# A change to a kernel

A Trainium2 kernel in raw Bass. Each change is traced through the code before it is run; then its result is given, and at the end why.

## The inputs

From the reference program:

~~~python
kernel_name = 'mk_prb_d1_jaxref_r4_85c1eb'
~~~

The reference program's inputs, by name, type and shape:

~~~text
L0_attn_x: float32 [4, 512, 512]
L0_attn_w_in: float32 [512, 2320]
L0_attn_conv_w: float32 [1280, 4]
L0_attn_conv_b: float32 [1280]
L0_attn_dt_bias: float32 [16]
L0_attn_A_log: float32 [16]
L0_attn_D: float32 [16]
L0_attn_norm_w: float32 [1024]
L0_attn_w_out: float32 [1024, 512]
L0_ffn_W1: float32 [2048, 512]
L0_ffn_W2: float32 [512, 2048]
L0_ffn_W3: float32 [2048, 512]
~~~

## The kernel

This version passes the check below. Parts that the changes do not touch are left out, as marked.

~~~python
import numpy as np
import concourse.bass as bass
from concourse import mybir
from contextlib import ExitStack
FP32, FP16, BF16, I32 = mybir.dt.float32, mybir.dt.float16, mybir.dt.bfloat16, mybir.dt.int32
ALU, ACT, AX = mybir.AluOpType, mybir.ActivationFunctionType, mybir.AxisListType
P = 128
NB, L, D = 4, 512, 512
KD = D // P
E, NH, HD, NS = 1024, 16, 64, 128
QE = E // P
CONV = E + 2 * NS
MC, MZ = CONV // P, E // P
TAPS = 4
NC = L // P
HF = 2048
JF = HF // P
EPS = 1e-5
HID = 2.0 ** -24
XS = 1024.0
NT = MC + MZ + 2 * JF
PARTS, W2R = 5, 4
AHEAD = 3
FREE_BANK = 3
DT = 2 * E + 2 * NS
B_TILE, C_TILE = QE, QE + 1
CONV_ORDER = [B_TILE, C_TILE] + list(range(QE))
G0 = 4
N_FRONT = MC + MZ
G1_PIECES = ((4, 8), (8, 12), (12, 16), (16, 18))
RING = (("1", 0), ("3", 0), ("1", 1), ("3", 1), ("1", 2), ("3", 2), ("1", 3), ("3", 3))
NRING = 5
RING_AT = {key: n for n, key in enumerate(RING)}
KC = 4
RAWS = 6
RAW_LEAD = 8
FIRST = ("B G1Q C C0 G1S C1 Z0 DT C2 KA0 Z1 KA1 C3 Z2 K0 SUM KA2 C4 Z3 K1 KA3 C5 Z4 K2 C6 Z5 K3 KS WOL C7 E0 Z6 Z7 "
         "F0 F1 F2 F3 A0").split()
SPLITS = {0: (3,), 3: (4, 5, 6)}
FRONT = "CZCCZCZCZCZCPCZCZCPZ"
FIRST_AT = ([("WOQ", q, q // 2 + 1) for q in range(8)] + [("WOS", 0, 6)] +
            [("WOH", q, at) for q, at in enumerate((7, 7, 8, 8, 9, 10, 11, 12))] +
            [("XL", 0, 15), ("HL", 0, 28), ("W2S", 0, 29)] +
            [("F", m, at) for m, at in enumerate((2, 4, 6, 8, 10, 12, 14, 16, 18, 20, 22, 24), 4)] +
            [("H", j, 30 + j) for j in range(JF)])
STEP_FIRST = {"T": (3, 8, 17, 26), "E": (None, 7, 14, 22), "X": (4, 11, 18, 29), "Y": (7, 14, 22, 32), "N": (9, 16, 24, 34), "Q": (9, 16, 24, 34),
              "V": (11, 18, 26, 36), "W": (14, 20, 28, 38)}
PREP_FIRST = {"LN": 28}
STEP_AT = {
    "T": (3, 7, 17, 26),
    "X": (3, 11, 18, 29),
    "S": (6, 12, 20, 27),
    "R": (8, 16, 24, 35),
    "E": (None, 6, 14, 22),
    "Y": (6, 14, 22, 32),
    "N": (8, 16, 24, 34),
    "Q": (8, 16, 24, 34),
    "V": (10, 18, 26, 36),
    "W": (12, 20, 28, 38),
}
PREP_AT = {"LN": 35, "XT": 40, "DT": 41, "SUM": 48}
def first_front():
    tokens = []
    for t in FIRST:
        head = t if t in ("G1S", "G1Q", "KS") or not t[-1].isdigit() else t[:-1]
        i = 0 if head == t else int(t[-1])
        tokens.append(("C", B_TILE) if t == "B" else ("C", C_TILE) if t == "C" else (head, i))
    return tokens
# ... lines 69 to 91 left out
    for at, _, item in sorted(steps):
# ... lines 93 to 96 left out
WEIGHTS, EVICTED = ("C", "Z", "A", "U"), ("C", "Z", "A", "U", "H")
SCHEDULES = [make_schedule(b) for b in range(NB)]
STREAMS = [[key for key in s if key[0] in WEIGHTS] for s in SCHEDULES]
POS = [{key: n for n, key in enumerate(s)} for s in STREAMS]
LAST = SCHEDULES[NB - 1]
assert all(s == STREAMS[1] for s in STREAMS[1:])
def make_evictions():
    order = [(b, key) for b, s in enumerate(SCHEDULES) for key in s if key[0] in EVICTED]
    return {k: n for n, k in enumerate(order)}
EVICTION = make_evictions()
def make_banks(b):
    users = [key for key in SCHEDULES[b] if key[0] in WEIGHTS + ("F",)]
    return {key: ((4 + n, None) if n < 2 else ((n - 2) % 3, users[n - 3] if n >= 5 else None))
            for n, key in enumerate(users)}
BANKS = [make_banks(b) for b in range(NB)]
def make_tanhs(b):
    stream, keys = STREAMS[b], []
    for n, key in enumerate(stream):
        keys += [key] * (key[0] in "ZA") + [stream[n - 1]] * (n > 0 and stream[n - 1][0] == "C")
    return keys
TANH_KEYS = [make_tanhs(b) for b in range(NB)]
TANH = [{key: n for n, key in enumerate(keys)} for keys in TANH_KEYS]
NTANH = len(TANH[0])
C_ORDER = {i: n for n, i in enumerate(CONV_ORDER)}
def splits_at(p):
    if p < max(SPLITS):
        return SPLITS.get(p, ())
    return SPLITS.get(p, (p + AHEAD,) if p + AHEAD < NT else ())
class Signal:
    def __init__(self, sem, per_batch, start):
        self.sem, self.per_batch, self.start = sem, per_batch, start
    def at(self, nb, i):
        assert nb * self.per_batch + self.start + i >= 0
        return nb * self.per_batch + (self.start + i + 1)
class Steps:
    def __init__(self, sem):
        self.sem, self.n = sem, 0
    def step(self, ins):
        ins.then_inc(self.sem, 1)
        self.n += 1
        return self.n
def build(nc, x, w_in, w_dt, w1, w3, w2, w_out, conv_w, conv_b, dt_bias, a_log, d_cols, norm_w, consts, out):
    w2_mid = nc.dram_tensor("w2_mid", (P, JF, D), FP32, kind="Internal").ap()
    w2_parts = nc.dram_tensor("w2_parts", (JF, P, 2 * D), FP16, kind="Internal").ap()
    w_parts = nc.dram_tensor("w_parts", (NT, P, 2 * KD * P), FP16, kind="Internal").ap()
    cs_rows = nc.dram_tensor("cs_rows", (NB, NC, NH, P), FP32, kind="Internal").ap()
    ecs_rows = nc.dram_tensor("ecs_rows", (NB, NC, NH, P), FP32, kind="Internal").ap()
    ctx = ExitStack()
    with ctx:
        def sb(name, shape, dt=FP32):
            return ctx.enter_context(nc.sbuf_tensor(name, shape, dt))
        def sem(name):
            return ctx.enter_context(nc.semaphore(name))
# ... lines 150 to 158 left out
        dtb, nega, dcol, nw = sb("dtb", [P, NH]), sb("nega", [P, NH]), sb("dcol", [P, QE]), sb("nw", [P, QE])
# ... lines 160 to 170 left out
        used = [0]
        def view(words, dt=FP32):
            a = arena[:, used[0]:used[0] + words]
            used[0] += words
            return a if dt == FP32 else a.bitcast(dt)
        def cut(v, n):
            return v.rearrange("p (a b) -> p a b", a=n)
        def at(start, words):
            return arena[:, start:start + words]
        hid_at = used[0]
        hid_hi, hid_lo = cut(view(JF * L // 2, FP16), JF), cut(view(JF * L // 2, FP16), JF)
        XT = cut(view(MC * L), MC)
        gz = cut(view(MZ * L), MZ)
        csbc_at = used[0]
        csbc, Eb = cut(view(NH * P), NH), cut(view(NH * P), NH)
        Xdt_at = used[0]
        Xdt, Xdec, ecsb, state, t1, XD, y = (view(E) for _ in range(7))
        Bs, Gm = view(P), view(P)
# ... lines 189 to 204 left out
        w2s_at = used[0]
        w2s = [cut(view(D, FP16), 2) for _ in range(W2R)]
        xraw_at = used[0]
        xraw = cut(view(NC * D), NC)
        racc_at = used[0]
        racc = cut(view(NC * D), NC)
        xr_at = used[0]
        xr = [view(D) for _ in range(2)]
        W4 = NC * NH
        dr, de, du, dl, dm, dtv, av, cs_s, dec, tot = (view(W4) for _ in range(10))
        csT, ecsT = view(L)[0:NH, :], view(L)[0:NH, :]
        st = cut(view(NC * 6), NC)
        mv = cut(view(NC * 2), NC)
        lv, lr, lt, lm = (view(NC) for _ in range(4))
        rstd, nmr, rp1, nmr_cur, rp1_cur = (view(NC) for _ in range(5))
        assert used[0] <= arena_words
        TILE = KD * P
        CHUNK = 4 * TILE
        staged = at(hid_at, 2 * G0 * TILE + 8 * TILE).rearrange("p (n c) -> p n c", c=TILE)
# ... lines 224 to 237 left out
        def front_raw(p):
            return raw[p] if p < 2 else staged[:, p - 2, :].rearrange("p (k m) -> p k m", k=KD)
        def raw_tile(p):
            return front_raw(p) if p < N_FRONT else raws[(p - N_FRONT) % RAWS]
        ps = ctx.enter_context(nc.psum_tensor("ps", [P, 8 * L], FP32))
        def bank(i, n=1):
            return ps[:, i * L:(i + n) * L]
# ... lines 245 to 257 left out
        d_xraw, d_cst, d_csbc, d_ecsb, d_out = sem("d_xraw"), sem("d_cst"), sem("d_csbc"), sem("d_ecsb"), sem("d_out")
# ... lines 259 to 270 left out
        def signal(name, per_batch, start=0):
            signals.append(Signal(sem(name), per_batch, start))
            return signals[-1]
# ... lines 274 to 289 left out
        pe_diag = signal("pe_diag", NC, 1)
        pe_tot = signal("pe_tot", NC)
        pe_mean = signal("pe_mean", NC)
        pe_wout = signal("pe_wout", NC, 1)
        gm_ok = signal("gm_ok", NC)
        xdt_ok = signal("xdt_ok", NC)
        bs_ok = signal("bs_ok", NC)
        xd_ok = signal("xd_ok", NC)
        xdec_ok = signal("xdec_ok", NC - 1)
        emin_ok = signal("emin_ok", NC, 1)
        eexp_ok = signal("eexp_ok", NC)
        m_ok = signal("m_ok", NC)
        t1_ok = signal("t1_ok", NC - 1, 1)
        t2_ok = signal("t2_ok", NC - 1)
        state0_ok = signal("state0_ok", 1)
        sdec_ok = signal("sdec_ok", NC - 2)
        state_ok = signal("state_ok", NC - 2)
        diag_read = signal("diag_read", NC, 1)
        ygate_ok = signal("ygate_ok", NC)
        sq_ok = signal("sq_ok", NC)
# ... lines 310 to 328 left out
        sums_ok = signal("sums_ok", 1)
# ... lines 330 to 332 left out
        N_PAR = 6
        def evicted(b, key):
            return evac.at(0, EVICTION[b, key])
        def weight_tile(key):
            kind, i = key
            return w1[i] if kind == "A" else w3[i]
        def group(p):
            return IN0 if p < G0 else IN1 if p < N_FRONT else W13
        def tile_bank(b, key):
            return bank(BANKS[b][key][0])
        def out_bank(c):
            return (bank(FREE_BANK), bank(FREE_BANK)) if c < NC - 1 else (bank(5), bank(5))
        block = ctx.enter_context(nc.Block())
        def load_raw(sp, p):
            q = p - N_FRONT
            if q >= RAWS:
                sp.wait_ge(w_lo.sem, w_lo.at(0, p - RAWS))
            elif q < 2:
                sp.wait_ge(w_lo.sem, w_lo.at(0, q))
            sp.dma_start(raws[q % RAWS].rearrange("p k m -> p (k m)"), weight_tile(STREAMS[0][p])).then_inc(d_raw[q % RAWS], 16)
        def load_w2_raw(sp, k):
            sp.wait_ge(w_lo.sem, w_lo.at(0, k + 3 if k % 2 == 0 else k + 10))
            sp.dma_start(w2_pair[k].rearrange("p (n d) -> p n d", n=2),
                         w2[2 * k:2 * k + 2].rearrange("n p d -> p n d")).then_inc(d_w2r[k], 16)
        def load_h(sp, j):
            if j >= W2R:
                sp.wait_ge(h_done, j - W2R + 1)
            sp.dma_start(h_raw[j % W2R], w2_mid[:, j, :]).then_inc(d_h[j % W2R], 16)
        def store_parts(sp, p):
            sp.wait_ge(w_lo.sem, w_lo.at(0, p))
            sp.dma_start(w_parts[POS[1][STREAMS[0][p]]], parts[p % PARTS]).then_inc(d_wst[p % PARTS], 16)
        def load_parts(sp, g):
            sp.wait_ge(tile_done.sem, tile_done.at(0, g - PARTS))
            if g < NT + PARTS:
                first = POS[0][STREAMS[1][g - NT]]
                sp.wait_ge(d_wst[g % PARTS], (NT // PARTS) * 16)
                sp.wait_ge(d_wst[first % PARTS], (first // PARTS + 1) * 16)
            sp.dma_start(parts[g % PARTS], w_parts[g % NT]).then_inc(d_parts[g % PARTS], 16)
        def load_w2(sp, b, j):
            sp.wait_ge(w2_used.sem, w2_used.at(b, j - W2R))
            sp.dma_start(w2s[j % W2R], w2_parts[j].rearrange("p (a d) -> p a d", a=2)).then_inc(d_w2s[j % W2R], 16)
        def load_ring(sp, n):
            what, k = RING[n]
            if n >= NRING:
                before, kb = RING[n - NRING]
                if before == "1":
                    sp.wait_ge(k_act, kb + 1)
                else:
                    sp.wait_ge(k_pool, 4 * (kb + 1))
            src = {"1": w1, "3": w3}[what]
            sp.dma_start(ring[n % NRING].rearrange("p (n c) -> p n c", n=4),
                         src[4 * k:4 * k + 4].rearrange("n p c -> p n c")).then_inc(d_ring[n % NRING], 16)
        @block.sync
        def _(sp):
# ... lines 387 to 400 left out
            for b in range(NB):
                for kind, i in SCHEDULES[b]:
# ... lines 403 to 411 left out
                        if NT <= g < NB * NT:
                            load_parts(sp, g)
                    if kind == "K":
                        for n in range(NRING + 2 * i, min(NRING + 2 * i + 2, len(RING))):
                            load_ring(sp, n)
                    elif kind == "F":
                        sp.wait_ge(f_out_ok, i + 1)
                        sp.dma_start(w2_mid[i * 8:(i + 1) * 8].rearrange("a j d -> (a j) d"), w2m[i % 2]).then_inc(d_mid[i % 2], 16)
                    elif kind == "HL":
                        sp.wait_ge(emin_ok.sem, emin_ok.at(0, NC - 1))
                        for s in range(2):
                            sp.wait_ge(d_mid[s], 16 * (JF // 2))
                        for j in range(W2R):
                            load_h(sp, j)
                    elif kind == "H":
                        if i + W2R < JF:
                            load_h(sp, i + W2R)
                        sp.wait_ge(evac.sem, evicted(0, (kind, i)))
                        sp.dma_start(w2_parts[i].rearrange("p (a d) -> p a d", a=2), w2s[i % W2R]).then_inc(d_w2st[i % W2R], 16)
# ... lines 431 to 434 left out
                    elif kind == "XL":
                        if b == 0:
                            sp.wait_ge(wo_l, QE)
                        sp.wait_ge(pe_xt.sem, pe_xt.at(b, NC - 1))
                        sp.dma_start(xraw, x[b + 1].rearrange("(t p) d -> p t d", p=P)).then_inc(d_xraw, 16)
# ... lines 440 to 451 left out
        def three(out_ap, lhs, rhs, n):
            for i in range(n):
                for s, (a, c) in enumerate(((0, 0), (0, 1), (1, 0))):
                    ins = nc.tensor.matmul(out_ap, lhs(i, a), rhs(i, c), start=(i == 0 and s == 0),
                                           stop=(i == n - 1 and s == 2))
            return ins
        def xt_bank(nb, t):
            return bank((6, 7, 5, 6)[t] if nb == 1 else 4 + t)
        def pe_transposes(pe, nb, quarters=range(NC)):
            for t in quarters:
# ... lines 462 to 469 left out
                for k in range(KD):
                    ins = nc.tensor.transpose(xt_bank(nb, t)[:, k * P:(k + 1) * P], xraw[:, t, k * P:(k + 1) * P], ident)
                ins.then_inc(pe_xt.sem, 1)
        def pe_dt_proj(pe, nb):
            if nb == 0:
                pe.wait_ge(wdt_l, 1)
            pe.wait_ge(xl_ok.sem, xl_ok.at(nb, NC - 1))
            xs, ws = (xh, xl), (wdt_hi, wdt_lo)
            for t in range(NC):
                ins = three(bank(6)[:, t * NH:(t + 1) * NH], lambda k, a: xs[a][:, k, t * P:(t + 1) * P],
                            lambda k, c: ws[c][:, k, :], KD)
            ins.then_inc(pe_dt.sem, 1)
        def pe_cumsums(pe, nb):
            pe.wait_ge(dt_a.sem, dt_a.at(nb, 0))
            nc.tensor.matmul(bank(7)[:, 0:W4], tri_le, av, start=True, stop=True)
            nc.tensor.matmul(bank(7)[:, W4:2 * W4], tri_gt, av, start=True, stop=True)
            nc.tensor.matmul(bank(7)[:, 2 * W4:3 * W4], ones, av, start=True, stop=True).then_inc(pe_sums.sem, 1)
            for t in range(NC):
                ins = nc.tensor.matmul(bank(6)[0:NH, t * P:(t + 1) * P], av[:, t * NH:(t + 1) * NH], tri_le,
                                       start=True, stop=True)
            ins.then_inc(pe_cst.sem, 1)
        def pe_norm(pe, lo, hi, done):
            nc.tensor.matmul(bank(FREE_BANK)[:, 0:hi - lo], ones, row_sq[:, lo:hi], start=True, stop=True).then_inc(done, 1)
        @block.tensor
        def _(pe):
# ... lines 495 to 501 left out
            for b in range(NB):
# ... lines 503 to 516 left out
                def project(key):
                    p = POS[b][key]
                    if b == 0:
                        pe.wait_ge(w_lo.sem, w_lo.at(0, p))
                        if p == 0:
                            pe.wait_ge(xl_ok.sem, xl_ok.at(0, NC - 1))
                    else:
                        pe.wait_ge(d_parts[p % PARTS], ((b - 1) * (NT // PARTS) + p // PARTS + 1) * 16)
                    to = claim(key)
                    w = (part_hi[p % PARTS], part_lo[p % PARTS])
                    three(to, lambda k, a: w[a][:, k, :], lambda k, c: xs[c][:, k, :], KD).then_inc(tile_done.sem, 1)
                for kind, i in SCHEDULES[b]:
# ... lines 529 to 590 left out
                    elif kind == "S":
# ... lines 592 to 602 left out
                        if c < NC - 1:
                            pe.wait_ge(xdec_ok.sem, xdec_ok.at(b, c))
                            for h in range(2):
                                ins = nc.tensor.matmul(bank(4 + h), Bs, Xdec[:, h * L:(h + 1) * L], start=True, stop=True)
                            ins.then_inc(pe_state.sem, 1)
                    elif kind == "Y":
                        pe.wait_ge(m_ok.sem, m_ok.at(b, c))
                        if c > 0:
                            pe.wait_ge(t1_ok.sem, t1_ok.at(b, c - 1))
                        for h in range(NH):
                            r, q = HD * (h % 2), h // 2
                            ins = nc.tensor.matmul(bank(6, 2)[r:r + HD, q * P:(q + 1) * P], Xdt[:, h * HD:(h + 1) * HD],
                                                   Eb[:, h, :], start=True, stop=True)
                        ins.then_inc(pe_diag.sem, 1)
                    elif kind == "N":
                        pe.wait_ge(sq_ok.sem, sq_ok.at(b, c))
# ... lines 619 to 628 left out
                    elif kind == "W":
                        if b == 0 and c == 0:
                            pe.wait_ge(wo_l, QE)
                        pe.wait_ge(yl_ok.sem, yl_ok.at(b, c))
                        pe.wait_ge(mean_read.sem, mean_read.at(b, c))
                        ys = (yh, yl)
                        three(out_bank(c)[1], lambda q, a: ys[a][:, q, :], lambda q, d: wos[d][:, q, :], QE).then_inc(pe_wout.sem, 1)
                    elif kind == "G":
                        pe.wait_ge(hid_l.sem, hid_l.at(b, i))
# ... lines 638 to 642 left out
                        for t in (0, FREE_BANK, 1, 2):
# ... lines 644 to 647 left out
                            for s, (a, d) in enumerate(((0, 0), (0, 1), (1, 0))):
                                ins = nc.tensor.matmul(bank(t), hw[a][:, i, t * P:(t + 1) * P], w2s[i % W2R][:, d, :],
                                                       start=(i == 0 and s == 0), stop=(i == JF - 1 and s == 2),
                                                       skip_group_check=True)
                        ins.then_inc(w2_used.sem, 1)
                    elif kind == "XT":
                        pe.wait_ge(diag_read.sem, diag_read.at(b, NC - 1))
# ... lines 655 to 660 left out
        def act_xn(act, nb):
            act.wait_ge(ln_ok.sem, ln_ok.at(nb, 0))
            for t in range(NC):
                nc.scalar.activation(xraw[:, t, :], xraw[:, t, :], ACT.Identity, bias=nmr[:, t:t + 1],
                                     scale=rstd[:, t:t + 1]).then_inc(xn_ok.sem, 1)
        def act_xh(act, nb, quarters=range(NC)):
            for t in quarters:
                act.wait_ge(pe_xt.sem, pe_xt.at(nb, t))
                nc.scalar.activation(xh[:, :, t * P:(t + 1) * P], xt_bank(nb, t).rearrange("p (k n) -> p k n", k=KD),
                                     ACT.Copy, scale=XS).then_inc(xh_ok.sem, 1)
        def act_dt(act, steps, nb):
            act.wait_ge(dt_raw.sem, dt_raw.at(nb, 0))
            k = steps.step(nc.scalar.activation(de, dr, ACT.Abs))
            act.wait_ge(steps.sem, k)
            nc.scalar.activation(de, de, ACT.Exp, scale=-1.0).then_inc(dt_exp.sem, 1)
            act.wait_ge(dt_u.sem, dt_u.at(nb, 0))
            nc.scalar.activation(dl, du, ACT.Ln).then_inc(dt_ln.sem, 1)
        def act_sums(act, steps, nb):
            act.wait_ge(pe_sums.sem, pe_sums.at(nb, 0))
            nc.scalar.activation(cs_s, bank(7)[:, 0:W4], ACT.Copy)
            nc.scalar.activation(dec, bank(7)[:, W4:2 * W4], ACT.Exp)
            nc.scalar.activation(tot, bank(7)[:, 2 * W4:3 * W4], ACT.Exp).then_inc(sums_ok.sem, 1)
            act.wait_ge(pe_cst.sem, pe_cst.at(nb, 0))
            if nb > 0:
                act.wait_ge(d_cst, nb * 32)
            nc.scalar.activation(csT, bank(6)[0:NH, :], ACT.Copy).then_inc(cst_ok.sem, 1)
            nc.scalar.activation(ecsT, bank(6)[0:NH, :], ACT.Exp).then_inc(ecst_ok.sem, 1)
            act.wait_ge(cst_ok.sem, cst_ok.at(nb, 0))
            act.dma_start(cs_rows[nb].rearrange("c h l -> h c l"), csT.rearrange("h (c l) -> h c l", c=NC)).then_inc(d_cst, 16)
            act.wait_ge(ecst_ok.sem, ecst_ok.at(nb, 0))
            act.dma_start(ecs_rows[nb].rearrange("c h l -> h c l"), ecsT.rearrange("h (c l) -> h c l", c=NC)).then_inc(d_cst, 16)
        @block.scalar
        def _(act):
# ... lines 694 to 699 left out
            def square(junk, w, column, done):
                nc.scalar.activation(junk, w, ACT.Square, accum_out=row_sq[:, column:column + 1]).then_inc(done, 1)
# ... lines 702 to 712 left out
            nc.scalar.activation(xraw[:, NC - 1, :], xraw[:, NC - 1, :], ACT.Identity, bias=nmr[:, NC - 1:NC],
                                 scale=rstd[:, NC - 1:NC]).then_inc(xn_act, 1)
            def split_hi(p):
                if p < N_FRONT:
                    act.wait_ge(scale_g0 if p < G0 else scale_g1, 1)
                else:
                    act.wait_ge(d_raw[(p - N_FRONT) % RAWS], ((p - N_FRONT) // RAWS + 1) * 16)
                    act.wait_ge(scale_13, 1)
                act.wait_ge(tile_done.sem, tile_done.at(0, p - PARTS))
                if p >= PARTS:
                    act.wait_ge(d_wst[p % PARTS], (p // PARTS) * 16)
                n = group(p)
                nc.scalar.activation(part_hi[p % PARTS], raw_tile(p), ACT.Copy, scale=scl[:, n:n + 1]).then_inc(w_hi.sem, 1)
            act_xh(act, 0, (0, 1))
            split_hi(0)
            act_xh(act, 0, (2, 3))
            for p in range(1, AHEAD):
                split_hi(p)
            nc.scalar.activation(wdt_hi[:], wdt_raw, ACT.Copy, scale=scl[:, IN0:IN0 + 1]).then_inc(wdt_h, 1)
            act.wait_ge(d_par, 16 * N_PAR)
            nc.scalar.activation(nega[:], nega[:], ACT.Exp).then_inc(alog_e, 1)
            for k in range(2):
                act.wait_ge(d_g1[k], 16)
                act.wait_ge(sq_g0 if k == 0 else sq_g1, 3 if k == 0 else k)
                square(sq_act[0], staged[:, G1_PIECES[k][0] - 2:G1_PIECES[k][1] - 2, :].rearrange("p n c -> p (n c)"), SQ_G1 + k, sq_g1)
            for b in range(NB):
                def tanh_slot(key):
                    n = TANH[b][key]
                    if n < 2:
                        if b > 0:
                            act.wait_ge(evac.sem, evicted(b - 1, STREAMS[b - 1][NT - 1]))
                        return tb[n % 2]
                    kind, i = TANH_KEYS[b][n - 2]
                    if kind == "C":
                        act.wait_ge(xt_done.sem, xt_done.at(b, C_ORDER[i]))
                    else:
                        act.wait_ge(evac.sem, evicted(b, (kind, i)))
                    return tb[n % 2]
                def finish(key):
# ... lines 752 to 764 left out
                    elif kind in "ZA":
                        slot = tanh_slot(key)
                        act.wait_ge(tile_done.sem, tile_done.at(b, p))
                        nc.scalar.activation(slot, src, ACT.Tanh, scale=(f_half if kind == "Z" else f_13)[:, 0:1]).then_inc(tanh_ok.sem, 1)
                    else:
                        if i == 0:
                            act.wait_ge(w2_used.sem, w2_used.at(b, -1))
                        act.wait_ge(evac.sem, evicted(b, key))
                        nc.scalar.activation(hid_hi[:, i, :], hs[i % 2], ACT.Copy).then_inc(hid_h.sem, 1)
                    if p > 0 and STREAMS[b][p - 1][0] == "C":
                        last = STREAMS[b][p - 1]
# ... lines 776 to 778 left out
                for kind, i in SCHEDULES[b]:
# ... lines 780 to 800 left out
                    elif kind == "F":
# ... lines 802 to 809 left out
                        act.wait_ge(f_done, i + 1)
                        nc.scalar.activation(w2m[i % 2], tile_bank(0, (kind, i)), ACT.Copy).then_inc(f_out_ok, 1)
                    elif kind == "H":
                        act.wait_ge(h_done, i + 1)
# ... lines 814 to 816 left out
                        else:
                            act.wait_ge(w2_used.sem, w2_used.at(0, i - W2R))
                            act.wait_ge(d_w2st[i % W2R], 16 * (i // W2R))
                        nc.scalar.activation(w2s[i % W2R][:, 0, :], bank(4), ACT.Copy, scale=f_had[:, 0:1]).then_inc(had_hi, 1)
                    elif kind == "WOQ":
                        act.wait_ge(d_wo, 16)
# ... lines 823 to 826 left out
                    elif kind == "WOH":
                        act.wait_ge(scale_wo, 1)
                        nc.scalar.activation(wo_hi[:, i, :], wo_raw[:, i, :], ACT.Copy, scale=nws[:, i:i + 1]).then_inc(wo_h, 1)
                    elif kind == "E":
                        if b == 0 and c == 0:
                            act.wait_ge(k_pool, 4 * KC)
                            act.wait_ge(k_act, KC)
                        elif b == 1 and c == 0:
                            act.wait_ge(h_done, JF)
                        act.wait_ge(d_cst, (b + 1) * 32)
                        act.wait_ge(emin_ok.sem, emin_ok.at(b, c - 1))
                        act.dma_start(csbc.rearrange("p h l -> p (h l)"),
                                      cs_rows[b, c].rearrange("h l -> (h l)").partition_broadcast(P)).then_inc(d_csbc, 16)
                        if c > 0:
                            act.wait_ge(t1_ok.sem, t1_ok.at(b, c - 2))
                            for r in range(2):
                                act.dma_start(ecsb[HD * r:HD * r + HD, :].rearrange("p (q l) -> p q l", q=QE),
                                              ecs_rows[b, c].rearrange("(q r) l -> r q l", r=2)[r].partition_broadcast(HD)).then_inc(d_ecsb, 16)
                    elif kind == "T":
                        if b == 0 and c == 0:
                            act.wait_ge(k_sums, KC)
                        act.wait_ge(mamba_evac.sem, mamba_evac.at(b, max(c - 2, -1)))
                        act.dma_start(xr[c % 2], x[b, c * P:(c + 1) * P, :]).then_inc(d_xr[c % 2], 16)
                        act.wait_ge(pe_b.sem, pe_b.at(b, c))
                        nc.scalar.activation(Bs, bank(6)[:, 0:P], ACT.Copy).then_inc(bs_ok.sem, 1)
                    elif kind == "X":
                        act.wait_ge(emin_ok.sem, emin_ok.at(b, c))
                        nc.scalar.activation(Eb, Eb, ACT.Exp).then_inc(eexp_ok.sem, 1)
                    elif kind == "S":
                        if c == 0:
                            act.wait_ge(pe_state.sem, pe_state.at(b, 0))
                            nc.scalar.activation(state, bank(4, 2), ACT.Copy).then_inc(state0_ok.sem, 1)
                    elif kind == "Y":
                        act.wait_ge(ygate_ok.sem, ygate_ok.at(b, c))
                        nc.scalar.activation(t1, y, ACT.Square, accum_out=ssum).then_inc(sq_ok.sem, 1)
                    elif kind == "N":
                        act.wait_ge(yscl_ok.sem, yscl_ok.at(b, c))
                        act.wait_ge(pe_wout.sem, pe_wout.at(b, c - 1))
                        nc.scalar.activation(yh, y.rearrange("p (q l) -> p q l", q=QE), ACT.Copy, scale=yscl).then_inc(yh_ok.sem, 1)
                    elif kind == "LN":
                        act_xn(act, i)
# ... lines 868 to 904 left out
        def dve_xl(dve, nb, quarters=range(NC)):
            for t in quarters:
                dve.wait_ge(xh_ok.sem, xh_ok.at(nb, t))
                nc.vector.scalar_tensor_tensor(out=xl[:, :, t * P:(t + 1) * P], in0=xt_bank(nb, t).rearrange("p (k n) -> p k n", k=KD),
                                               scalar=XS, in1=xh[:, :, t * P:(t + 1) * P], op0=ALU.mult,
                                               op1=ALU.subtract).then_inc(xl_ok.sem, 1)
        def heads(v):
            return v.rearrange("p (c h) -> p c h", c=NC)
        def dve_dt(dve, steps, nb):
# ... lines 914 to 917 left out
            dve.wait_ge(dt_exp.sem, dt_exp.at(nb, 0))
            nc.vector.tensor_scalar(du, de, 1.0, None, ALU.add).then_inc(dt_u.sem, 1)
            dve.wait_ge(dt_u.sem, dt_u.at(nb, 0))
            k = steps.step(nc.vector.scalar_tensor_tensor(out=de, in0=du, scalar=-1.0, in1=de, op0=ALU.add, op1=ALU.subtract))
# ... lines 922 to 933 left out
        def _(dve):
            steps = Steps(dve_steps)
            nc.vector.memset(row_sq[:], 2.0 ** -60).then_inc(guards, 1)
            def to_scale(n, sums, op):
                v, h = total[:, n:n + 1], half[:, n:n + 1]
                k = steps.step(nc.vector.tensor_reduce(out=v, in_=sums, axis=AX.X, op=op))
                dve.wait_ge(steps.sem, k)
                k = steps.step(nc.vector.tensor_scalar(h.bitcast(I32), v.bitcast(I32), 1, 0x3F800000, ALU.logical_shift_right,
                                                       ALU.bitwise_and))
                dve.wait_ge(steps.sem, k)
                steps.step(nc.vector.tensor_scalar(scl[:, n:n + 1].bitcast(I32), h.bitcast(I32), -1, 204 << 23, ALU.mult, ALU.add))
                k = steps.step(nc.vector.tensor_scalar(inv[:, n:n + 1].bitcast(I32), h.bitcast(I32), 1, 50 << 23, ALU.mult, ALU.add))
                dve.wait_ge(steps.sem, k)
# ... lines 947 to 954 left out
            def split_lo(p):
                dve.wait_ge(w_hi.sem, w_hi.at(0, p))
                n = group(p)
                nc.vector.scalar_tensor_tensor(out=part_lo[p % PARTS], in0=raw_tile(p), scalar=scl[:, n:n + 1],
                                               in1=part_hi[p % PARTS], op0=ALU.mult, op1=ALU.subtract).then_inc(w_lo.sem, 1)
# ... lines 960 to 981 left out
            for b in range(NB):
                def silu_conv(key):
                    n = TANH[b][key]
                    dve.wait_ge(tanh_ok.sem, tanh_ok.at(b, n))
                    nc.vector.scalar_tensor_tensor(out=XT[:, key[1], :], in0=tb[n % 2], scalar=1.0,
                                                   in1=acc[C_ORDER[key[1]] % 2], op0=ALU.add,
                                                   op1=ALU.mult).then_inc(xt_done.sem, 1)
# ... lines 989 to 1027 left out
                for kind, i in SCHEDULES[b]:
# ... lines 1029 to 1064 left out
                    elif kind == "H":
                        dve.wait_ge(had_hi, i + 1)
                        nc.vector.scalar_tensor_tensor(out=w2s[i % W2R][:, 1, :], in0=bank(4), scalar=f_had[:, 0:1],
                                                       in1=w2s[i % W2R][:, 0, :], op0=ALU.mult, op1=ALU.subtract).then_inc(evac.sem, 1)
                    elif kind == "WOS":
                        dve.wait_ge(sum_wo, 1)
                        to_scale(WO, bank(FREE_BANK)[:, 0:9], ALU.add)
                        steps.step(nc.vector.tensor_copy(f_out[:], inv[:, WO:WO + 1]))
                        nc.vector.tensor_scalar(nws[:], nw[:], scl[:, WO:WO + 1], None, ALU.mult).then_inc(scale_wo, 1)
                    elif kind == "WOH":
                        dve.wait_ge(wo_h, i + 1)
                        nc.vector.scalar_tensor_tensor(out=wo_lo[:, i, :], in0=wo_raw[:, i, :], scalar=nws[:, i:i + 1],
                                                       in1=wo_hi[:, i, :], op0=ALU.mult, op1=ALU.subtract).then_inc(wo_l, 1)
                    elif kind == "T":
                        dve.wait_ge(pe_x.sem, pe_x.at(b, c))
                        nc.vector.tensor_tensor(Xdt.rearrange("p (h d) -> p h d", h=NH),
                                                bank(4, 2).rearrange("p (h d) -> p h d", h=NH),
                                                dtv[:, c * NH:(c + 1) * NH].unsqueeze(2).to_broadcast([P, NH, HD]),
                                                ALU.mult).then_inc(xdt_ok.sem, 1)
                        dve.wait_ge(pe_g.sem, pe_g.at(b, c))
                        nc.vector.tensor_tensor(Gm, bank(7)[:, 0:P], tri_le, ALU.mult).then_inc(gm_ok.sem, 1)
                    elif kind == "X":
                        dve.wait_ge(eexp_ok.sem, eexp_ok.at(b, c))
                        dve.wait_ge(gm_ok.sem, gm_ok.at(b, c))
                        nc.vector.tensor_tensor(Eb, Eb, Gm.unsqueeze(1).to_broadcast([P, NH, P]), ALU.mult).then_inc(m_ok.sem, 1)
                    elif kind == "S":
                        if c > 0:
                            dve.wait_ge(pe_off.sem, pe_off.at(b, c - 1))
                            dve.wait_ge(d_ecsb, (b * (NC - 1) + c) * 32)
                            nc.vector.tensor_tensor(t1, bank(6, 2), ecsb, ALU.mult).then_inc(t1_ok.sem, 1)
                    elif kind == "R":
                        if 0 < c < NC - 1:
                            dve.wait_ge(pe_state.sem, pe_state.at(b, c))
                            dve.wait_ge(sdec_ok.sem, sdec_ok.at(b, c - 1))
                            nc.vector.tensor_tensor(state, bank(4, 2), state, ALU.add).then_inc(state_ok.sem, 1)
                    elif kind == "Y":
                        dve.wait_ge(pe_diag.sem, pe_diag.at(b, c))
                        if c > 0:
                            dve.wait_ge(t2_ok.sem, t2_ok.at(b, c - 1))
                        else:
                            dve.wait_ge(xd_ok.sem, xd_ok.at(b, c))
                        nc.vector.tensor_tensor(y, bank(6, 2), XD, ALU.add).then_inc(diag_read.sem, 1)
                        dve.wait_ge(diag_read.sem, diag_read.at(b, c))
                        y3 = y.rearrange("p (q l) -> p q l", q=QE)
# ... lines 1109 to 1124 left out
                    elif kind == "V":
                        y3 = y.rearrange("p (q l) -> p q l", q=QE)
                        dve.wait_ge(yh_ok.sem, yh_ok.at(b, c))
                        nc.vector.scalar_tensor_tensor(out=yl, in0=y3, scalar=yscl, in1=yh, op0=ALU.mult,
                                                       op1=ALU.subtract).then_inc(yl_ok.sem, 1)
                        dve.wait_ge(pe_mean.sem, pe_mean.at(b, c))
                        nc.vector.tensor_scalar(nv, out_bank(c)[0][:, 1:2], EPS, None, ALU.add).then_inc(mean_read.sem, 1)
                        dve.wait_ge(mean_read.sem, mean_read.at(b, c))
                        rsqrt(dve, steps, nv, nr, ntmp, yhalf)
# ... lines 1134 to 1158 left out
        def _(pool):
            for b in range(NB):
                for kind, i in SCHEDULES[b]:
                    c = i
                    if kind == "U":
                        pool.wait_ge(hid_h.sem, hid_h.at(b, i))
                        nc.gpsimd.tensor_tensor(hid_lo[:, i, :], hs[i % 2], hid_hi[:, i, :], ALU.subtract).then_inc(hid_l.sem, 1)
                    elif kind == "KA":
                        n = RING_AT["3", i]
                        pool.wait_ge(d_ring[n % NRING], 16 * (n // NRING + 1))
                        if i >= 2:
                            pool.wait_ge(k_sums, i - 1)
                        for s in range(4):
                            piece = slice(s * TILE, (s + 1) * TILE)
                            nc.gpsimd.tensor_tensor(sq_pool[i % 2][:, piece], ring[n % NRING][:, piece], ring[n % NRING][:, piece],
                                                    ALU.mult).then_inc(k_pool, 1)
                    elif kind == "E":
                        pool.wait_ge(d_csbc, (b * NC + (c + 1)) * 16)
                        pool.wait_ge(sums_ok.sem, sums_ok.at(b, 0))
                        pool.wait_ge(pe_diag.sem, pe_diag.at(b, c - 1))
                        for h in range(NH):
                            ins = nc.gpsimd.tensor_scalar(Eb[:, h, :], csbc[:, h, :], cs_s[:, c * NH + h:c * NH + h + 1], 0.0,
                                                          ALU.subtract, ALU.min)
                        ins.then_inc(emin_ok.sem, 1)
                    elif kind == "T":
                        pool.wait_ge(xt_done.sem, xt_done.at(b, MC - 1))
                        pool.wait_ge(diag_read.sem, diag_read.at(b, c - 1))
                        for q in range(QE):
                            ins = nc.gpsimd.tensor_scalar(XD[:, q * P:(q + 1) * P], XT[:, q, c * P:(c + 1) * P], dcol[:, q:q + 1],
                                                          None, ALU.mult)
                        ins.then_inc(xd_ok.sem, 1)
                        if c < NC - 1:
                            pool.wait_ge(xdt_ok.sem, xdt_ok.at(b, c))
                            nc.gpsimd.tensor_tensor(Xdec.rearrange("p (h d) -> p h d", h=NH), Xdt.rearrange("p (h d) -> p h d", h=NH),
                                                    dec[:, c * NH:(c + 1) * NH].unsqueeze(2).to_broadcast([P, NH, HD]),
                                                    ALU.mult).then_inc(xdec_ok.sem, 1)
                    elif kind == "S" and c > 0:
                        pool.wait_ge(t1_ok.sem, t1_ok.at(b, c - 1))
                        pool.wait_ge(xd_ok.sem, xd_ok.at(b, c))
                        nc.gpsimd.tensor_tensor(XD, XD, t1, ALU.add).then_inc(t2_ok.sem, 1)
                        if c < NC - 1:
                            nc.gpsimd.tensor_tensor(state.rearrange("p (h d) -> p h d", h=NH), state.rearrange("p (h d) -> p h d", h=NH),
                                                    tot[:, c * NH:(c + 1) * NH].unsqueeze(2).to_broadcast([P, NH, HD]),
                                                    ALU.mult).then_inc(sdec_ok.sem, 1)
def constants():
    k = np.arange(P)
    signs = 1.0 - 2.0 * (np.array([[bin(a & c).count("1") for c in k] for a in k]) % 2)
    sixteen = np.kron(signs[:16, :16], np.eye(8))
    return np.concatenate([np.eye(P), k[:, None] <= k[None, :], k[:, None] > k[None, :],
                           np.ones((P, P)), signs, sixteen], axis=1).astype(np.float32)
def kernel(L0_attn_x, L0_attn_w_in, L0_attn_conv_w, L0_attn_conv_b, L0_attn_dt_bias, L0_attn_A_log, L0_attn_D,
# ... lines 1210 to 1214 left out
    def tiled(w, columns):
        return np.stack([w[:, col:col + P].reshape(KD, P, P).transpose(1, 0, 2).reshape(P, KD * P) for col in columns])
# ... lines 1217 to 1219 left out
    def shuffled(w):
        return w.reshape(JF, 8, 16, D).transpose(0, 2, 1, 3).reshape(HF, D).T
# ... lines 1222 to 1238 left out
    args = [nc.dram_tensor(n, a.shape, mybir.dt.from_np(a.dtype), kind="ExternalInput").ap() for n, a in arrays.items()]
    out = nc.dram_tensor("out", (NB, L, D), FP32, kind="ExternalOutput").ap()
# ... lines 1241 to 1244 left out
~~~

## The check

Each version is built for the chip and then run in the instruction-level simulator with its race detector on. The run must end, and the outputs must be finite and agree with the reference within bounds. A version can fail by a data race, a semaphore race, a deadlock, NaN or inf, wrong values, a read of memory that it has not written, or a refusal by the build. The simulator fills memory that was never written with NaN and refuses most reads of bytes that still belong to an earlier tile.

## Change 1, to the kernel above

~~~diff
--- before.py
+++ after.py
@@ -1083,6 +1083,14 @@
                                                 ALU.mult).then_inc(xdt_ok.sem, 1)
                         dve.wait_ge(pe_g.sem, pe_g.at(b, c))
                         nc.vector.tensor_tensor(Gm, bank(7)[:, 0:P], tri_le, ALU.mult).then_inc(gm_ok.sem, 1)
+                    elif kind == "E":
+                        dve.wait_ge(d_csbc, (b * NC + (c + 1)) * 16)
+                        dve.wait_ge(sums_ok.sem, sums_ok.at(b, 0))
+                        dve.wait_ge(pe_diag.sem, pe_diag.at(b, c - 1))
+                        for h in range(NH):
+                            ins = nc.vector.tensor_scalar(Eb[:, h, :], csbc[:, h, :], cs_s[:, c * NH + h:c * NH + h + 1], 0.0,
+                                                          ALU.subtract, ALU.min)
+                        ins.then_inc(emin_ok.sem, 1)
                     elif kind == "X":
                         dve.wait_ge(eexp_ok.sem, eexp_ok.at(b, c))
                         dve.wait_ge(gm_ok.sem, gm_ok.at(b, c))
@@ -1172,21 +1180,11 @@
                             piece = slice(s * TILE, (s + 1) * TILE)
                             nc.gpsimd.tensor_tensor(sq_pool[i % 2][:, piece], ring[n % NRING][:, piece], ring[n % NRING][:, piece],
                                                     ALU.mult).then_inc(k_pool, 1)
-                    elif kind == "E":
-                        pool.wait_ge(d_csbc, (b * NC + (c + 1)) * 16)
-                        pool.wait_ge(sums_ok.sem, sums_ok.at(b, 0))
-                        pool.wait_ge(pe_diag.sem, pe_diag.at(b, c - 1))
-                        for h in range(NH):
-                            ins = nc.gpsimd.tensor_scalar(Eb[:, h, :], csbc[:, h, :], cs_s[:, c * NH + h:c * NH + h + 1], 0.0,
-                                                          ALU.subtract, ALU.min)
-                        ins.then_inc(emin_ok.sem, 1)
                     elif kind == "T":
                         pool.wait_ge(xt_done.sem, xt_done.at(b, MC - 1))
                         pool.wait_ge(diag_read.sem, diag_read.at(b, c - 1))
-                        for q in range(QE):
-                            ins = nc.gpsimd.tensor_scalar(XD[:, q * P:(q + 1) * P], XT[:, q, c * P:(c + 1) * P], dcol[:, q:q + 1],
-                                                          None, ALU.mult)
-                        ins.then_inc(xd_ok.sem, 1)
+                        nc.gpsimd.tensor_tensor(XD.rearrange("p (q l) -> p q l", q=QE), XT[:, 0:QE, c * P:(c + 1) * P],
+                                                dcol[:].unsqueeze(2).to_broadcast([P, QE, P]), ALU.mult).then_inc(xd_ok.sem, 1)
                         if c < NC - 1:
                             pool.wait_ge(xdt_ok.sem, xdt_ok.at(b, c))
                             nc.gpsimd.tensor_tensor(Xdec.rearrange("p (h d) -> p h d", h=NH), Xdt.rearrange("p (h d) -> p h d", h=NH),
~~~

### Trace

1. Hunks in order.
 - Hunk 1 adds an `elif kind == "E"` branch to the vector block. It waits on `d_csbc`, `sums_ok` and `pe_diag`, runs 16 `nc.vector.tensor_scalar` from `csbc` and `cs_s` into `Eb`, and increments `emin_ok` on the last.
 - Hunk 2a removes the same branch, with its three waits, from the pool block.
 - Hunk 2b, in pool `T`, replaces 8 `tensor_scalar` writes of `XD` by one `tensor_tensor` over [P, 8, 128], with `XT[:, 0:QE, ...]` and a broadcast `dcol`. `xd_ok` still gets one increment.

2. Are the operands legal? `csbc`, `Eb` and `cs_s` are fp32 arena views in SBUF, starting at partition 0. The scalar `cs_s[:, k:k+1]` is a [P, 1] pointer and 0.0 an immediate. One tensor input per instruction means no clash of start quadrants. For pool, `MC = 1280/128 = 10` and `QE = 8`, so `XT[:, 0:8, c*128:(c+1)*128]` is [128, 8, 128]. `XD` has 1024 words, cut into 8 x 128. `dcol` is `[P, QE]`, unsqueezed and broadcast to [P, 8, 128], the form already used with `dec`. Nothing is in PSUM. For element (q, l) the product is still `XT * dcol[q]`, so the values do not change.

3. Does one increment on the sixteenth DVE instruction cover all sixteen? The Trainium skill states that VectorE's queue is strict FIFO. The sixteen write disjoint 128-word slices and none reads another's output, so no same-engine read-after-write arises inside the loop. `emin_ok` still rises 4 per batch from one branch.

4. Is `Eb` ordered around its new writer? For c = 1: E1 waits `pe_diag.at(b, 0)`, which follows PE's Y0 matmuls reading `Eb`. Those waited `m_ok` (the DVE multiply), which waited `eexp_ok` (the ACT exp), which waited `emin_ok`. E1 therefore writes after every earlier access. For c = 0 the wait is on the previous batch's last Y, or on the start value 1 in batch 0. The chain is closed by `dve.wait_ge(pe_diag.sem, pe_diag.at(b, c - 1))`.

5. `csbc` and `cs_s`. The broadcast DMA is issued after `act.wait_ge(emin_ok.sem, emin_ok.at(b, c - 1))`, so it cannot overwrite `csbc` before the DVE read ends. `d_csbc` reaches 16, 32, 48, 64 in batch 0, and the next DMA is not issued until E has consumed the last. The next batch's `cs_s` write waits `pe_sums`; PE first waited `dt_a` from `dve_dt`, queued on DVE after E3 of the old batch, and ACT X3 waited `emin_ok` too.

6. Can DVE hang at E c, now blocking its own queue? Later batches use E at 6, 14, 22 for c = 1, 2, 3; Y(c-1) sits at the same 6, 14, 22. E1 needs PE Y0, which needs `m_ok` from X0 at 3. E2 at 14 needs Y1: X1 is at 11, and `t1_ok` from S1 at 12. E3 at 22 needs Y2: X2 at 18, S2 at 20. In batch 0, E1 is at 7 with Y0 at 7 and X0 at 4; E2 and E3 are at 14 and 22 again, with X1 11 and X2 18. All DVE producers come earlier.
   Does the tie between E and Y matter? The sort key is left out. If Y(c-1) comes first, DVE has given `ygate_ok` before E, so ACT's Y passes and ACT reaches its E. If E comes first, ACT issues its DMA before blocking on `ygate_ok`. Neither order forms a cycle.

7. ACT's E waits on what? `emin_ok(c-1)` from E(c-1), `t1_ok.at(b, c-2)` from S(c-1) and `d_cst`: all from earlier steps. S c on DVE waits `d_ecsb`, issued in ACT's E c; S1 at 12 follows E1 at 6. X c on ACT waits `emin_ok(c)`: X1 at 11 after E1. No wait points forward.

8. E0 of batch 0 stands after C7 in `FIRST`. ACT waits `k_pool >= 16` and `k_act >= 4` before the DMA. KA0 to KA3 and K0 to K3, KS and SUM all precede E0. Pool's KA3 needs ring entry 7, loaded by SP at K1 after `k_act >= 2`. SP's printed `load_raw` before K1 (K1 follows C5, p = 11) needs `w_lo` a few tiles ahead, and DVE at C7 (p = 15) has split ahead by `AHEAD = 3`. `claim` and part of SP's loop are left out, so no cycle can be read from them. For E0 of batch 1 ACT waits `h_done >= JF`; the H items are at 30 to 45 of batch 0, before it.

9. What did pool lose with the three waits? First `sums_ok`: pool T reads `dec`, written by ACT in SUM, with no wait of its own on it. It does wait `xdt_ok.at(b, c)`. DVE's T0 comes after E0, where DVE now waits `sums_ok`, so `dec` is ordered through `xdt_ok`. `tot` in pool S comes after that as well, and after `t1_ok` from DVE.

10. Then `pe_diag`. Does pool T c+1 overwrite `Xdec` while PE S c reads it? T waits `diag_read.at(b, c)`, which DVE raises after `pe_diag(c)`. S is at 6, 12, 20 and its Y at 6, 14, 22; for c = 0 in the tie, `xdt_ok(1)` also stands behind PE T1 at 7 through `pe_x`, after S0 at 6. The buffer is safe both ways.

11. Then `d_csbc`. `XD` may overlay staging or ring memory in batch 0; the arena map is left out. Formerly pool reached T0 only after the DMA, hence after `k_pool` and `k_act`. Now T0 writes `XD` after `xt_done.at(0, 9)`. That is C7's, since `CONV_ORDER` ends in 7. Its tanh follows the next stream tile Z6, so on ACT it is behind E0 and E0's waits on `k_pool` and `k_act`; `tanh_ok` carries those to DVE and `xt_done` to pool. In batch 1, `h_done` is carried likewise: DVE's H items wait `had_hi`, which ACT raises after `h_done`, before DVE raises `xt_done(1, 9)`.

12. Who relied on `emin_ok` as a sign of pool progress? SP's HL waits `emin_ok.at(0, 3)` before loading `h_raw`; that still covers the last `csbc` read. The reuse of `dec` in the next batch follows `xdec_ok(2)`, PE S2, then `pe_sums`. Reuse of `tot` follows `sdec_ok`, DVE R2, `dt_a`, `pe_sums`. Reuse of `Xdt` by DVE T1 follows `xdec_ok(0)` through PE S0 and then `pe_x`. `state` in pool S is read after `t1_ok`, and DVE R waits `sdec_ok`.

13. Weighing. No wait in the printed lines points forward, and each lost wait has a replacement path. The riskiest access is pool's read of `dec`, closed by `pool.wait_ge(xdt_ok.sem, xdt_ok.at(b, c))` behind DVE's new `sums_ok` wait; next is the first `XD` write in batch 0, closed by `xt_done`. The remaining doubt lies in the schedule and the arena lines left out. The forecast is a pass.

Verdict before the run: it passes the check (chance of passing: 83 in 100).

### Result

The version passed the check. It also gave the right result on a Trainium2 chip.

## Why change 1 passed

A near version produced NaN or inf:

~~~text
NonfiniteError: dt.float32@arena_set+17536:[[45669, 128], [1, 128]]_acted has 4211 nonfinite elements, 25.701904296875%
~~~

From that version to this one (the hunks that bear on the fault; 6 others are left out):

~~~diff
--- before.py
+++ after.py
@@ -678,5 +678,5 @@
         def act_sums(act, steps, nb):
             act.wait_ge(pe_sums.sem, pe_sums.at(nb, 0))
-            nc.scalar.activation(cs_neg, bank(7)[:, 0:W4], ACT.Copy, scale=-1.0)
+            nc.scalar.activation(cs_s, bank(7)[:, 0:W4], ACT.Copy)
             nc.scalar.activation(dec, bank(7)[:, W4:2 * W4], ACT.Exp)
             nc.scalar.activation(tot, bank(7)[:, 2 * W4:3 * W4], ACT.Exp).then_inc(sums_ok.sem, 1)
@@ -850,13 +850,7 @@
                         act.wait_ge(pe_b.sem, pe_b.at(b, c))
                         nc.scalar.activation(Bs, bank(6)[:, 0:P], ACT.Copy).then_inc(bs_ok.sem, 1)
-                    elif kind in ("X", "XB"):
-                        if kind == "X":
-                            act.wait_ge(d_csbc, (b * NC + (c + 1)) * 16)
-                            act.wait_ge(sums_ok.sem, sums_ok.at(b, 0))
-                            act.wait_ge(pe_diag.sem, pe_diag.at(b, c - 1))
-                        first_head = 0 if kind == "X" else NH // 2
-                        for h in range(first_head, first_head + NH // 2):
-                            nc.scalar.activation(Eb[:, h, :], csbc[:, h, :], ACT.Exp,
-                                                 bias=cs_neg[:, c * NH + h:c * NH + h + 1]).then_inc(eexp_ok.sem, 1)
+                    elif kind == "X":
+                        act.wait_ge(emin_ok.sem, emin_ok.at(b, c))
+                        nc.scalar.activation(Eb, Eb, ACT.Exp).then_inc(eexp_ok.sem, 1)
                     elif kind == "S":
                         if c == 0:
@@ -1090,9 +1084,16 @@
                         dve.wait_ge(pe_g.sem, pe_g.at(b, c))
                         nc.vector.tensor_tensor(Gm, bank(7)[:, 0:P], tri_le, ALU.mult).then_inc(gm_ok.sem, 1)
-                    elif kind == "XB":
-                        dve.wait_ge(eexp_ok.sem, eexp_ok.at(b, (c + 1) * NH - 1))
+                    elif kind == "E":
+                        dve.wait_ge(d_csbc, (b * NC + (c + 1)) * 16)
+                        dve.wait_ge(sums_ok.sem, sums_ok.at(b, 0))
+                        dve.wait_ge(pe_diag.sem, pe_diag.at(b, c - 1))
+                        for h in range(NH):
+                            ins = nc.vector.tensor_scalar(Eb[:, h, :], csbc[:, h, :], cs_s[:, c * NH + h:c * NH + h + 1], 0.0,
+                                                          ALU.subtract, ALU.min)
+                        ins.then_inc(emin_ok.sem, 1)
+                    elif kind == "X":
+                        dve.wait_ge(eexp_ok.sem, eexp_ok.at(b, c))
                         dve.wait_ge(gm_ok.sem, gm_ok.at(b, c))
-                        nc.vector.scalar_tensor_tensor(out=Eb, in0=Eb, scalar=1.0, in1=Gm.unsqueeze(1).to_broadcast([P, NH, P]), op0=ALU.min,
-                                                       op1=ALU.mult).then_inc(m_ok.sem, 1)
+                        nc.vector.tensor_tensor(Eb, Eb, Gm.unsqueeze(1).to_broadcast([P, NH, P]), ALU.mult).then_inc(m_ok.sem, 1)
                     elif kind == "S":
                         if c > 0:
~~~

The easiest place to break is the value given to `ACT.Exp`. `Gm` keeps only entries where the partition index is at most the column (`tri_le`). The masked entries still pass through the exponential first, and there `csbc` minus `cs_s` can be a large positive number. The moved DVE line keeps the clamp: `0.0, ALU.subtract, ALU.min` bounds the argument at zero, so `nc.scalar.activation(Eb, Eb, ACT.Exp)` cannot overflow.

The near version fused the subtraction into the activation as `bias=cs_neg[...]` and clamped afterwards, with `op0=ALU.min` against 1.0 on DVE. Its message names a [128, 128] activation output with 4211 nonfinite elements. That is 25.70% of 16384, less than the strictly masked triangle's 8128. It is likely one head of `Eb`: the near version's activations into `Eb[:, h, :]` have that shape, though the message does not print the name. The check refuses inf on the way, so the later minimum came too late. Whether that version would give right values on a chip is not run.

The rule is from the message and the check. The ordering also holds: `dve.wait_ge(pe_diag.sem, pe_diag.at(b, c - 1))` protects `Eb`, and pool reaches `dec` through `xdt_ok`, behind DVE's `sums_ok` wait.

The trace in hindsight. Steps 4, 6 and 9 decided the ordering. The trace never examined why the clamp must precede the exponential; step 2 names 0.0 only as a legal immediate.

Step 8 is false in "K1 follows C5, p = 11": in `FIRST`, K1 follows Z3, p = 10, and precedes C5, p = 11. Its ring argument stands: K1 loads entry 7 after `k_act` reaches 2. The same sentence's claim that `load_raw` before K1 needs `w_lo` a few tiles ahead is not shown: the printed function waits for tiles 0 and 1 on its first two loads, for none on the next four, and for `p - RAWS` only from p = 24, and its call is left out.

Steps 5, 6, 8, 9 and 11 lean partly on left-out `dve_dt`, `make_schedule`, `claim`, `finish` or the arena map; E0's place in later batches has `None` in `STEP_AT`. The pass settles those doubts for this build: no hang and no race was reported, and the chip run gave the right result.

To carry over. When a masked exponential is moved or fused, check that its argument is clamped before the activation, since this check refuses an inf that a later minimum would remove. When a block moves to another engine, list which later reads on the old engine relied on its waits.
